# A change to a kernel

A Trainium2 kernel in raw Bass. Each change is traced through the code before it is run; then its result is given, and at the end why.

## The inputs

From the reference program:

~~~python
kernel_name = 'mk_early_fusion_d4_tok_img1024_r4_9e746f'
~~~

The reference program's inputs, by name, type and shape:

~~~text
x: float32 [16, 3, 96, 96]
txt: float32 [16, 77, 256]
L0_tok_W1: float32 [768, 256]
L0_tok_b1: float32 [256]
L0_tok_W2: float32 [256, 256]
L0_tok_b2: float32 [256]
L0_attn_W_dt: float32 [256, 256]
L0_attn_b_dt: float32 [256]
L0_attn_W_B: float32 [16, 256]
L0_attn_W_C: float32 [16, 256]
L0_attn_D_param: float32 [256]
L0_attn_A_log: float32 [256, 16]
L0_attn_gamma: float32 [256]
L0_attn_beta: float32 [256]
L0_ffn_gate_w: float32 [15, 256]
L0_ffn_fc1_w: float32 [15, 512, 256]
L0_ffn_fc1_b: float32 [15, 512]
L0_ffn_geglu_mult: float32 [15, 256]
L0_ffn_fc2_w: float32 [15, 256, 256]
L0_ffn_fc2_b: float32 [15, 256]
L0_ffn_s_fc1_w: float32 [1024, 256]
L0_ffn_s_fc1_b: float32 [1024]
L0_ffn_s_geglu_mult: float32 [512]
L0_ffn_s_fc2_w: float32 [256, 512]
L0_ffn_s_fc2_b: float32 [256]
L1_attn_W_f: float32 [768, 256]
L1_attn_b_f: float32 [768]
L1_attn_W_down: float32 [256, 384]
L1_ffn_W_fc: float32 [1024, 256]
L1_ffn_ln_w: float32 [1024]
L1_ffn_ln_b: float32 [1024]
L1_ffn_W_proj: float32 [256, 1024]
L2_attn_W_theta: float32 [64, 256]
L2_attn_W_phi: float32 [64, 256]
L2_attn_W_g: float32 [256, 256]
L2_ffn_w_gate: float32 [1024, 256]
L2_ffn_w_up: float32 [1024, 256]
L2_ffn_w_down: float32 [256, 1024]
L3_attn_params: float32 [16, 136]
L3_attn_Wv: float32 [256, 256]
L3_attn_bv: float32 [256]
L3_attn_Wo: float32 [256, 256]
L3_attn_bo: float32 [256]
L3_ffn_w_router: float32 [256, 8]
L3_ffn_w1: float32 [8, 256, 1024]
L3_ffn_b1: float32 [8, 1024]
L3_ffn_w2: float32 [8, 1024, 256]
L3_ffn_b2: float32 [8, 256]
~~~

## The kernel

This version passes the check below. Parts that the changes do not touch are left out, as marked.

~~~python
import numpy as np
import concourse.bass as bass
from concourse import mybir
from contextlib import ExitStack
F32 = mybir.dt.float32
F16 = mybir.dt.float16
I32 = mybir.dt.int32
U32 = mybir.dt.uint32
ALU = mybir.AluOpType
ACT = mybir.ActivationFunctionType
AX = mybir.AxisListType
NB = 16
L = 113
LP = 36
D = 256
KC = D // 128
GB = 4
NG = NB // GB
GT = GB * L
T = NB * L
WS = 64.0
ROWS = ((0, 112), (112, 1))
EPS = 1e-5
def wait_alone(eng, core, sem, value):
    if not isinstance(value, int):
        value = eng.to_reg(value)
    eng.wait_ge(core.gate, 1)
    eng.wait_ge(sem, value)
# ... lines 29 to 31 left out
    def step(self, ins):
        ins.then_inc(self.sem, 1)
        self.n += 1
        self.eng.wait_ge(self.sem, self.base + self.n)
# ... lines 36 to 41 left out
    def sb(self, name, shape, dt=F32):
        return self.ctx.enter_context(self.nc.sbuf_tensor(f"{self.name}_{name}", shape, dt))
# ... lines 44 to 59 left out
def split_weights(st, core, loads, again=()):
# ... lines 61 to 84 left out
    def sb(self, name, shape, dt=F32):
        return self.ctx.enter_context(self.nc.sbuf_tensor(name, shape, dt, side="right"))
# ... lines 87 to 97 left out
    def high(self, act, n):
        act.wait_ge(self.landed[n], 16)
        act.activation(self.loads[n][2], self.buf[n][:], ACT.Copy, scale=WS).then_inc(self.hi_done, 1)
    def low(self, dve, n):
        dve.wait_ge(self.hi_done, n + 1)
        dve.scalar_tensor_tensor(self.loads[n][3], self.buf[n][:], WS, self.loads[n][2], ALU.mult, ALU.subtract)
# ... lines 104 to 129 left out
        dram, out, scale = self.mats[i]
# ... lines 131 to 151 left out
class SharedWeights:
    FC = 4
    def __init__(self, early):
        FC = self.FC
        self.s1_hi, self.s1_lo = (early.sb(f"shared_{n}", [128, KC, 2 * FC * 128], F16) for n in ("s1_hi", "s1_lo"))
        self.s2_hi, self.s2_lo = (early.sb(f"shared_{n}", [128, FC, D], F16) for n in ("s2_hi", "s2_lo"))
        self.b1 = early.sb("shared_b1", [128, 2 * FC])
        self.b2_hi, self.b2_lo = early.sb("shared_b2_hi", [1, D], F16), early.sb("shared_b2_lo", [1, D], F16)
class GruWeights:
    EC = 3
    def __init__(self, early):
        EC = self.EC
# ... lines 164 to 166 left out
class GeluWeights:
    FC, HF = 8, 1024
# ... lines 169 to 177 left out
class GluWeights:
    FC, HF = 8, 1024
# ... lines 180 to 329 left out
def mm3(pe, out, w_hi, w_lo, x_hi, x_lo, start, stop):
    pe.matmul(out, w_hi, x_hi, start=start, stop=False)
    pe.matmul(out, w_hi, x_lo, start=False, stop=False)
    return pe.matmul(out, w_lo, x_hi, start=False, stop=stop)
# ... lines 334 to 349 left out
def stage_tokens(nc, core, d, m):
    PC = 6
# ... lines 352 to 355 left out
        w1_hi, w1_lo = st.sb("w1_hi", [128, PC, D], F16), st.sb("w1_lo", [128, PC, D], F16)
        w2_hi, w2_lo = st.sb("w2_hi", [128, KC, D], F16), st.sb("w2_lo", [128, KC, D], F16)
        b2_hi, b2_lo = st.sb("b2_hi", [1, D], F16), st.sb("b2_lo", [1, D], F16)
        b1 = st.sb("b1", [128, KC])
# ... lines 360 to 413 left out
                def step(at):
                    copy_tokens(at)
                    mw.low(dve, at)
# ... lines 417 to 472 left out
def stage_features(nc, core, name, src, affine=None, full=None, rows=None):
    with Stage(nc, name) as st:
# ... lines 475 to 484 left out
        with nc.Block() as block:
# ... lines 486 to 522 left out
            def _(act):
                for i in range(NG // 2):
                    for u in range(2):
                        for c in range(KC):
                            cols = bass.ds(i * (2 * GT) + u * GT, GT)
                            act.wait_ge(tp_ready, i * 4 + (u * KC + c + 1))
                            if affine is not None:
                                act.activation(core.xt_hi[:, c, cols], tp[u][c][:, 0:GT], ACT.Identity,
                                               bias=affine[1][:, c:c + 1],
                                               scale=affine[0][:, c:c + 1]).then_inc(hi_done, 1)
# ... lines 533 to 603 left out
def need(eng, sem, value):
    if not isinstance(value, int) or value > 0:
        eng.wait_ge(sem, value)
NS = 16
def stage_ssm_inputs(nc, core, d, ssm):
    with Stage(nc, "ssmin") as st:
# ... lines 610 to 613 left out
        row, low = st.sb("row", [128, 1], I32), st.sb("low", [128, 1])
# ... lines 615 to 627 left out
        with nc.Block() as block:
# ... lines 629 to 655 left out
            def _(act):
# ... lines 657 to 663 left out
                for i in range(NG):
                    for c in range(KC):
                        act.wait_ge(pd_ready, i * 2 + (c + 1))
                        act.activation(az[c][:], pd[c][:, 0:GT], ACT.Abs, bias=b_dt[:, c:c + 1],
                                       scale=1.0 / WS).then_inc(pd_abs, 1)
# ... lines 669 to 707 left out
def stage_ssm_scan(nc, core, ssm):
    R = 4
    UN = KC * NS
    with Stage(nc, "scan") as st:
# ... lines 712 to 714 left out
        pb, py = ([st.ps(f"{n}{j}", [128, 512]) for j in range(2)] for n in ("pb", "py"))
# ... lines 716 to 723 left out
        with nc.Block() as block:
# ... lines 725 to 744 left out
            def _(pe):
# ... lines 746 to 762 left out
                def turn(q, c):
                    pe.wait_ge(y_out, q * KC + (c + 1))
                    need(pe, added, q * KC + c)
                    for j in range(GB):
                        last = pe.transpose(pt[0:L, j, :], yt[c][:, j * L:(j + 1) * L], core.ident[:])
                    last.then_inc(turned, 1)
# ... lines 769 to 784 left out
            def _(act):
                act.wait_ge(zeroed, KC)
                def copy_out(q):
                    for c in range(KC):
                        act.wait_ge(summed, q * UN + (UN - KC + c + 1))
                        need(act, turned, q * KC)
                        act.activation(yt[c][:], py[c][:, 0:GT], ACT.Copy).then_inc(y_out, 1)
                def body(q, behind):
                    cols = bass.ds(q * GT, GT)
                    for n in range(NS):
                        act.wait_ge(c_ready, q * NS + (n + 1))
                        need(act, weighed, q * UN + KC * (n - 1))
                        act.activation(ct[n % 2][:], pc[:, 0:GT], ACT.Copy).then_inc(c_copied, 1)
                        for c in range(KC):
                            u = n * KC + c
                            need(act, scanned, q * UN + (u + 1 - KC))
                            act.activation(abar[c][:, 0:GT].rearrange("p (b t) -> p b t", t=L)[:, :, 1:L],
                                           ssm.dt[:, c, cols].rearrange("p (b t) -> p b t", t=L)[:, :, 1:L],
                                           ACT.Exp, scale=ssm.a[:, c * NS + n:c * NS + n + 1]).then_inc(decay, 1)
# ... lines 804 to 808 left out
            def _(dve):
                for c in range(KC):
                    dve.memset(abar[c][:, 0:GT].rearrange("p (b t) -> p b t", t=L)[:, :, 0:1], 0.0).then_inc(zeroed, 1)
                def add_y(q, c):
                    dve.wait_ge(turned, q * KC + (c + 1))
# ... lines 814 to 838 left out
class At:
    def __init__(self, i, c, n=4):
        self.i, self.c, self.n, self.j = i, c, n, i * n + c
    def of(self, depth):
        return self.c % depth, self.i * (self.n // depth) + self.c // depth
    def __add__(self, k):
        return At(self.i, self.c + k, self.n)
def steps(eng, n, body):
    for c in range(n % 4):
        body(At(0, c))
    with eng.Fori(0, n // 4) as i:
        for c in range(4):
            body(At(i, n % 4 + c))
PACK = 6
class Moe:
    def __init__(self, name, experts, picks, in_chunks, hid_chunks, gelu, mult, norm):
        self.name, self.E, self.K, self.NF, self.FH = name, experts, picks, in_chunks, hid_chunks
        self.gelu, self.mult, self.norm = gelu, mult, norm
# ... lines 857 to 859 left out
        self.halves = 2 if KC * in_chunks * 128 > 1024 else 1
        self.steps = experts * self.halves
    def buffers(self, nc, ctx, weights):
        def sb(name, shape, dt, ctx=ctx):
            return ctx.enter_context(nc.sbuf_tensor(f"{self.name}_{name}", shape, dt))
        self.b1 = sb("b1", [128, self.E, self.NF], F32)
        self.router_hi, self.router_lo = (sb(n, [128, KC * self.E], F16) for n in ("router_hi", "router_lo"))
        self.b2_hi, self.b2_lo = (sb(n, [self.E, D], F16) for n in ("b2_hi", "b2_lo"))
        self.weight, self.slot = sb("weight", [L, NB, self.K], F32), sb("slot", [128, NB, self.K], U32)
        self.ids, self.expert = sb("ids", [128, self.blocks], U32), sb("expert", [1, self.blocks], I32)
        self.packed = sb("packed", [1, self.words], I32)
        self.w1_hi, self.w1_lo = (sb(n, [128, self.E, KC, self.NF * 128], F16, weights) for n in ("w1_hi", "w1_lo"))
# ... lines 872 to 877 stand in the diff
        self.n1 = KC * m.NF * 128
        self.buf = [st.sb(f"wbuf{p}", [128, (self.n1 + m.FH * D) // m.halves]) for p in range(depth)]
        self.landed, self.hi_done, self.lo_done = ([st.sem(f"w_{n}{p}") for p in range(depth)]
                                                   for n in ("landed", "hi", "lo"))
        self.small, self.ready = st.sem("small_landed"), st.sem("mult_ready")
        self.w1h, self.w1l, self.w2h, self.w2l = (w[:].rearrange("p e k n -> p e (k n)")
                                                  for w in (m.w1_hi, m.w1_lo, m.w2_hi, m.w2_lo))
        if m.mult:
            self.gain = st.sb("gain", [128, m.E, m.FH])
        self.router, self.b2 = st.sb("router", [128, KC * m.E]), st.sb("b2", [m.E, D])
    def parts(self, at, w1, w2):
        m, n1, buf = self.m, self.n1, self.buf[at.of(self.depth)[0]]
        if m.halves == 2:
            half, expert = at.of(2)
            return [((w1, w2)[half][:, bass.ds(expert, 1), :], buf[:], None)]
        e = bass.ds(at.j, 1)
        return [(w1[:, e, :], buf[:, 0:n1], None)] + [
            (w2[:, e, f * D:(f + 1) * D], buf[:, n1 + f * D:n1 + (f + 1) * D],
             self.gain[:, e, f:f + 1].rearrange("p a b -> p (a b)")) for f in range(m.FH)]
    def load_small(self, sp):
# ... lines 898 to 900 left out
        sp.dma_start(m.b1[:], d[m.name + "b1"]).then_inc(self.small, 16)
        sp.dma_start(self.router[:], d[m.name + "router"]).then_inc(self.small, 16)
        sp.dma_start(self.b2[:], d[m.name + "b2"]).then_inc(self.small, 16)
    def load(self, sp, at):
        b, uses = at.of(self.depth)
        sp.wait_ge(self.lo_done[b], uses)
        sp.dma_start(self.buf[b][:].rearrange("p (a n) -> p a n", a=1),
                     self.d[self.m.name + "w"][:, bass.ds(at.j, 1), :]).then_inc(self.landed[b], 16)
    def high(self, act, at):
        b, uses = at.of(self.depth)
        act.wait_ge(self.landed[b], uses * 16 + 16)
        for dst, src, g in self.parts(at, self.w1h, self.w2h):
            ins = act.activation(dst, src.rearrange("p (a n) -> p a n", a=1), ACT.Copy if g is None
                                 else ACT.Identity, scale=WS if g is None else g)
        ins.then_inc(self.hi_done[b], 1)
    def scale_small(self, dve):
# ... lines 917 to 922 left out
        else:
            dve.tensor_scalar(m.b1[:], m.b1[:], WS, None, ALU.mult).then_inc(self.ready, 2)
# ... lines 925 to 928 left out
        dve.scalar_tensor_tensor(m.b2_lo[:], self.b2[:], WS, m.b2_hi[:], ALU.mult,
                                 ALU.subtract).then_inc(self.ready, 1)
        dve.wait_ge(self.ready, 5)
    def low(self, dve, at):
        b, uses = at.of(self.depth)
        dve.wait_ge(self.hi_done[b], uses + 1)
        for (dst, src, g), (hi, _, _) in zip(self.parts(at, self.w1l, self.w2l),
                                             self.parts(at, self.w1h, self.w2h)):
            ins = dve.scalar_tensor_tensor(dst, src.rearrange("p (a n) -> p a n", a=1),
                                           WS if g is None else g, hi, ALU.mult, ALU.subtract)
        ins.then_inc(self.lo_done[b], 1)
def stage_route(nc, core, m, d):
    E, K, N = m.E, m.K, m.blocks
    with Stage(nc, m.name + "r") as st:
# ... lines 943 to 968 left out
        (log_ready, log_out, shifted, exped, masks, hot_ready, counts, blocks_hot, blocks_numbered, lanes_hot, ids_ready,
         comb_done, turned, comb_high, comb_split) = (st.sem(n) for n in (
# ... lines 971 to 980 left out
        with nc.Block() as block:
            @block.gpsimd
            def _(pool):
# ... lines 984 to 1000 left out
                for q in range(NG):
                    pool.wait_ge(blocks_hot, q + 1)
                    g = slice(q * GB, (q + 1) * GB)
                    pool.tensor_tensor(by_seq[:, g, :], by_seq[:, g, :], token[:, g].unsqueeze(2)
                                       .to_broadcast([L, GB, K * N]), ALU.mult).then_inc(blocks_numbered, 1)
            @block.tensor
            def _(pe):
# ... lines 1008 to 1020 left out
                for q in range(NG):
# ... lines 1022 to 1026 left out
                    last.then_inc(turned, 1)
# ... lines 1028 to 1044 left out
            def _(act):
                act.preload_act_table(ACT.Exp)
                act.wait_ge(log_ready, 1)
                act.activation(logit[:], plog[:], ACT.Copy, scale=1.0 / WS).then_inc(log_out, 1)
                act.wait_ge(shifted, 1)
                act.activation(prob[:], part[:], ACT.Exp).then_inc(exped, 1)
                for q in range(NG):
                    act.wait_ge(turned, q + 1)
                    act.activation(comb_hi[:, q * GT:(q + 1) * GT], pcomb[q % 2][:, 0:GT],
                                   ACT.Copy).then_inc(comb_high, 1)
            @block.vector
            def _(dve):
# ... lines 1057 to 1061 left out
                dve.tensor_tensor(part[:], logit[:], over_e(top[:]), ALU.subtract).then_inc(shifted, 1)
# ... lines 1063 to 1066 left out
                for b in range(NB):
                    ins = dve.max(vals[:, b, :], prob[:, b, :])
                ch.step(ins)
                for b in range(NB):
                    ins = dve.max_index(idx[:, b, :], vals[:, b, :], prob[:, b, :])
                ch.step(ins)
                ch.step(dve.tensor_copy(idxf[:], idx[:]))
                for k in range(K):
                    ins = dve.tensor_tensor(hot[k][:], iota_e[:].unsqueeze(1).to_broadcast([L, NB, E]),
# ... lines 1076 to 1096 left out
                def split_comb(q):
                    dve.wait_ge(comb_high, q + 1)
                    dve.tensor_tensor(comb_lo[:, q * GT:(q + 1) * GT], pcomb[q % 2][:, 0:GT],
                                      comb_hi[:, q * GT:(q + 1) * GT], ALU.subtract).then_inc(comb_split, 1)
# ... lines 1101 to 1114 left out
                ch.step(dve.tensor_tensor(base[:], bend[:], nblk[:], ALU.subtract))
                ch.step(dve.tensor_tensor(run[:], run[:], tot[:], ALU.subtract))
# ... lines 1117 to 1134 left out
                    add_bias(q * 2 + 1)
                ch.step(dve.tensor_tensor(past[:], bend[0:1, :].unsqueeze(1).to_broadcast([1, N, E]),
                                          iota_n[0:1, :].unsqueeze(2).to_broadcast([1, N, E]), ALU.is_le))
                dve.wait_ge(places, 1 + PACK)
                numbers = owner[:].rearrange("p w c -> p (w c)")[:, 0:N]
                ch.step(dve.tensor_reduce(out=numbers, in_=past[:], op=ALU.add, axis=AX.X))
                ch.step(dve.tensor_scalar(owner[:], owner[:], E - 1.0, None, ALU.min))
                dve.tensor_copy(m.expert[:], numbers)
                ch.step(dve.tensor_tensor(place[:], place[:], owner[:], ALU.mult))
                ch.step(dve.tensor_reduce(out=word[:], in_=place[:], op=ALU.add, axis=AX.X))
                ch.step(dve.tensor_copy(m.packed[:], word[:]))
                dve.wait_ge(ids_ready, 1)
                ch.step(dve.tensor_copy(m.ids[:], pids[:]))
# ... lines 1148 to 1161 stand in the diff
        py = [st.ps(f"py{p}", [128, 512]) for p in two]
        idx_ready, gathered, turned = ([st.sem(f"{n}{p}") for p in four] for n in ("idx_ready", "gathered", "turned"))
        xb_ready, h_ready, b1_ready, gate_ready, a_ready, hi_ready, lo_ready, y_ready, y_out, stored = (
# ... lines 1165 to 1170 stand in the diff
            @block.gpsimd
            def _(pool):
                if prepare is not None:
                    prepare.on_pool(pool)
                def gather(at):
                    p, before = at.of(4)
                    wait_alone(pool, core, turned[p], before)
                    pool.tensor_copy(idx[p][:], m.ids[:, bass.ds(at.j, 1)]).then_inc(idx_ready[p], 1)
                    wait_alone(pool, core, idx_ready[p], before + 1)
                    pool.indirect_dma_start(xg[p][:], None, m.rows[:, :],
                                            bass.IndirectOffsetOnAxis(ap=idx[p][:, 0:1], axis=0)
                                            ).then_inc(gathered[p], 16)
# ... lines 1183 to 1189 stand in the diff
                    bias(at)
                for n in range(3):
                    gather(At(0, n))
                steps(pool, N - 3, step)
                for n in range(N - 3, N):
                    bias(At(0, n))
            @block.tensor
            def _(pe):
                words = nc.values_load_multi_w_load_instructions(
                    m.packed[0:1, 0:m.words], engines=[mybir.EngineType.PE], min_val=0, max_val=16 ** PACK - 1)[1]
                def expert(n):
# ... lines 1201 to 1323 stand in the diff
                    p, before = at.of(2)
                    sp.wait_ge(y_out[p], before + 1)
                    sp.dma_start(m.out[bass.ds(at.j * 128, 128), :], yo[p][:]).then_inc(stored[p], 16)
                if prepare is not None:
                    prepare.on_sync(sp)
                steps(sp, N, store)
                if prepare is not None:
                    prepare.at_end(sp)
                sp.wait_ge(stored[0], 16 * ((N + 1) // 2))
                sp.wait_ge(stored[1], 16 * (N // 2))
class Combine:
    def __init__(self, st, m):
        self.m = m
        self.got = [[st.sb(f"got{j}{k}", [128, D]) for k in range(m.K)] for j in range(GB)]
        self.gathered = [st.sem(f"gathered{j}") for j in range(GB)]
        self.added, self.picks_added = st.sem("added"), st.sem("picks_added")
    def gather(self, pool, core):
        m = self.m
        for b in range(NB):
# ... lines 1343 to 1345 left out
            for k in range(m.K):
                pool.indirect_dma_start(self.got[j][k][:], None, m.out[:, :],
                                        bass.IndirectOffsetOnAxis(ap=m.slot[:, b, k:k + 1], axis=0)
                                        ).then_inc(self.gathered[j], 16)
    def add(self, dve, core, q, j):
        m = self.m
        dve.wait_ge(self.gathered[j], (q + 1) * (16 * m.K))
        b = bass.ds(q * GB + j, 1)
        for k in range(m.K):
            ins = dve.scalar_tensor_tensor(core.h[:, b, :], self.got[j][k][0:L, :].unsqueeze(1),
                                           m.weight[:, b, k:k + 1].rearrange("p a b -> p (a b)"), core.h[:, b, :],
                                           ALU.mult, ALU.add)
            if k < m.K - 1:
                ins.then_inc(self.picks_added, 1)
                dve.wait_ge(self.picks_added, (q * GB + j) * (m.K - 1) + (k + 1))
        ins.then_inc(self.added, 1)
def stage_combine(nc, core, m, out):
    with Stage(nc, m.name + "c") as st:
        combine = Combine(st, m)
        stored = st.sem("stored")
        rows = out.rearrange("b t d -> t b d")
        with nc.Block() as block:
            @block.sync
            def _(sp):
                for q in range(NG):
                    sp.wait_ge(combine.added, (q + 1) * GB)
                    for r, n in ROWS:
                        sp.dma_start(rows[r:r + n, q * GB:(q + 1) * GB, :],
                                     core.h[r:r + n, q * GB:(q + 1) * GB, :]).then_inc(stored, 16)
                sp.wait_ge(stored, 16 * len(ROWS) * NG)
# ... lines 1376 to 1382 left out
def stage_shared(nc, core, d, m, w, middle):
    FC = w.FC
    with Stage(nc, "shared") as st:
        s1_hi, s1_lo, s2_hi, s2_lo, b1, b2_hi, b2_lo = w.s1_hi, w.s1_lo, w.s2_hi, w.s2_lo, w.b1, w.b2_hi, w.b2_lo
        middle = middle(st)
        two, R = range(2), 3
        gate, a32 = ([st.sb(f"{n}{r}", [128, GT]) for r in range(R)] for n in ("gate", "a32"))
        a_hi, a_lo = ([st.sb(f"{n}{p}", [128, FC, GT], F16) for p in two] for n in ("a_hi", "a_lo"))
# ... lines 1391 to 1393 left out
        x_ready, g_ready, gated, a_ready, hi_ready, lo_ready = (st.sem(n) for n in (
# ... lines 1395 to 1397 left out
        with nc.Block() as block:
# ... lines 1399 to 1405 left out
            def _(pe):
                def features(q):
                    cols = slice(q * GT, (q + 1) * GT)
                    for f in range(FC):
                        n = q * FC + f
                        if n >= R:
                            pe.wait_ge(a_ready, n - R + 1)
# ... lines 1413 to 1418 left out
                def outputs(q):
                    pe.wait_ge(lo_ready, q * FC + FC)
# ... lines 1421 to 1437 left out
            def _(act):
                def high(q, f):
                    n = q * FC + f
                    act.wait_ge(a_ready, n + 1)
                    if f == 0 and q >= 2:
                        act.wait_ge(o_ready[0], (q - 1) * 2)
                        act.wait_ge(o_ready[1], (q - 1) * 2)
                    act.activation(a_hi[q % 2][:, f, :], a32[n % R][:], ACT.Copy).then_inc(hi_ready, 1)
                for q in range(NG):
                    for f in range(FC):
                        n = q * FC + f
                        act.wait_ge(g_ready, n + 1)
                        if n >= R:
                            act.wait_ge(a_ready, n - R + 1)
                        act.activation(gate[n % R][:], pg[n % R][:, 0:GT], ACT.Gelu, bias=b1[:, FC + f:FC + f + 1],
                                       scale=1.0 / WS).then_inc(gated, 1)
# ... lines 1454 to 1458 left out
            def _(dve):
                def low(q, f):
                    n = q * FC + f
                    dve.wait_ge(hi_ready, n + 1)
                    dve.tensor_tensor(a_lo[q % 2][:, f, :], a32[n % R][:], a_hi[q % 2][:, f, :],
                                      ALU.subtract).then_inc(lo_ready, 1)
                    combine.add(dve, core, q, f)
# ... lines 1466 to 1488 left out
def stage_gru(nc, core, d, w, late):
    EC = w.EC
    LS = L + 1
    with Stage(nc, "gru") as st:
        wf_hi, wf_lo, wd_hi, wd_lo, bf, nbf = w.wf_hi, w.wf_lo, w.wd_hi, w.wd_lo, w.bf, w.nbf
        late = late(st)
        two = range(2)
# ... lines 1496 to 1501 left out
        k_ready, x_ready, sig_ready, sum_ready, drive_ready, scanned, hi_ready, lo_ready = (
# ... lines 1503 to 1505 left out
        N = NG * EC
        unit = lambda n: divmod(n, EC)
        groups = lambda t: t.rearrange("p (b t) -> p b t", t=L)
        with nc.Block() as block:
# ... lines 1510 to 1545 left out
            def _(act):
                act.wait_ge(edges, 4)
                def gates(n):
# ... lines 1549 to 1551 left out
                    act.activation(keep[p][:, :, 1:LS], groups(pk[p][:, 0:GT]), ACT.Sigmoid, bias=nbf[:, e:e + 1],
                                   scale=-1.0 / WS)
                    act.activation(zg[p][:], pk[p][:, 0:GT], ACT.Sigmoid, bias=bf[:, e:e + 1], scale=1.0 / WS)
                    act.wait_ge(x_ready, n + 1)
                    act.activation(sx[p][:], px[p][:, 0:GT], ACT.Sigmoid, bias=bf[:, EC + e:EC + e + 1],
                                   scale=1.0 / WS)
                    act.activation(rx[p][:], px[p][:, 0:GT], ACT.Relu, bias=bf[:, EC + e:EC + e + 1],
                                   scale=1.0 / WS).then_inc(sig_ready, 1)
# ... lines 1560 to 1613 left out
def stage_bit_gelu(nc, core, d, w):
    FC, HF = 8, 1024
    wq, wp, lnw, lnb = w.wq, w.wp, w.lnw, w.lnb
    with Stage(nc, "bgm") as st:
        two = range(2)
# ... lines 1619 to 1623 left out
        a_hi, a_lo = ([st.sb(f"{n}{p}", [128, FC, GT], F16) for p in two] for n in ("a_hi", "a_lo"))
        ph = [st.ps(f"ph{p}", [L, HF]) for p in two]
# ... lines 1626 to 1628 left out
        h_ready, gelu_done, stats, aggr, normed = (st.sem(n) for n in (
            "h_ready", "gelu_done", "stats", "aggr", "normed"))
        eps_added = st.sem("eps_added")
        t_ready, hi_ready, full_ready, lo_ready = (st.sem(n) for n in (
# ... lines 1633 to 1645 left out
        with nc.Block() as block:
# ... lines 1647 to 1654 left out
            def _(pe):
                def hidden(q, u, j):
                    p = j % 2
                    need(pe, gelu_done, q * GB + (j - 1))
                    tok = bass.ds(q * GT + j * L, L)
                    for s in range(2):
                        n = 0
                        for k in range(KC):
                            for x in (core.xt_hi, core.xt_lo):
                                last = pe.matmul(ph[p][:, s * 512:(s + 1) * 512], x[:, k, tok],
                                                 wq[:, k, s * 512:(s + 1) * 512], start=n == 0, stop=n == 3)
                                n += 1
                    last.then_inc(h_ready, 1)
# ... lines 1668 to 1687 left out
            def _(act):
                def hidden(q, u, j):
                    p = j % 2
                    act.wait_ge(h_ready, q * GB + (j + 1))
                    need(act, normed, q * GB + (j - 1))
                    act.activation(g[p][:], ph[p][:], ACT.Gelu).then_inc(gelu_done, 1)
                def features(q, u, f):
# ... lines 1695 to 1699 left out
                    act.activation(full[f % 2][:], pt[f % 2][:, 0:GT], ACT.Identity, bias=lnb[:, f:f + 1],
                                   scale=lnw[:, f:f + 1]).then_inc(full_ready, 1)
# ... lines 1702 to 1706 left out
                def hidden(q, u, j):
                    p, n = j % 2, q * GB + j
                    if j == 0:
                        need(dve, t_ready, q * FC - FC)
                    dve.wait_ge(gelu_done, n + 1)
                    need(dve, pow_ready, n)
                    dve.bn_stats(six[:, 0, :], g[p][:, 0:512])
                    dve.bn_stats(six[:, 1, :], g[p][:, 512:1024]).then_inc(stats, 1)
                    wait_alone(dve, core, stats, n + 1)
                    dve.bn_aggr(mv[:], six[:].rearrange("p a n -> p (a n)")).then_inc(aggr, 1)
                    dve.wait_ge(aggr, n + 1)
                    dve.tensor_scalar(mv[:, 1:2], mv[:, 1:2], EPS, None, ALU.add).then_inc(eps_added, 1)
# ... lines 1719 to 1750 left out
        two = range(2)
# ... lines 1752 to 1838 left out
def stage_bit_glu(nc, core, d, w):
    FC, HF = 8, 1024
# ... lines 1841 to 1912 left out
                    def turn(at):
                        p, uses = at.of(2)
                        pe.wait_ge(quant, at.j + 1)
                        need(pe, copied[p], uses)
                        for f in range(FC):
                            last = pe.transpose(pt[p][:, f, 0:L], qi[p][:, f * 128:(f + 1) * 128],
                                                core.ident16[0:L, 0:L])
                        last.then_inc(t_ready[p], 1)
# ... lines 1921 to 1938 left out
                    def step(at):
                        halves(at.j + 1)
                        turn(at)
                        down(at + -1)
# ... lines 1943 to 1978 left out
                    def step(at, behind):
                        (p, before), j = at.of(2), at.j
                        for s_ in range(2):
                            dve.wait_ge(silu_done, j * 2 + (s_ + 1))
                            dve.scalar_tensor_tensor(gu[p][:, s_ * 512:(s_ + 1) * 512], pu[s_][:],
                                                     deq[:, bass.ds(j, 1), 1:2].rearrange("p a n -> p (a n)"),
                                                     s[s_][:], ALU.mult, ALU.mult).then_inc(gu_done, 1)
                        if behind:
                            add(at + -2)
                        dve.wait_ge(gu_done, j * 2 + 2)
                        ch = Chain(dve, chain_sem, j * 5)
                        ch.step(dve.tensor_reduce(out=amax[p][:], in_=gu[p][:], op=ALU.max, axis=AX.X,
                                                  apply_absolute_value=True))
                        ch.step(dve.tensor_scalar(amax[p][:], amax[p][:], 1e-5, None, ALU.max))
                        need(dve, o_free[p], before)
                        dve.tensor_scalar(dq[p][:], amax[p][:], scales[0:L, 2:3], 1.0 / 127.0, ALU.mult, ALU.mult)
                        ch.step(dve.reciprocal(sc[p][:], amax[p][:]))
                        ch.step(dve.tensor_scalar(sc[p][:], sc[p][:], 127.0, None, ALU.mult))
                        ch.step(dve.tensor_scalar(gu[p][:], gu[p][:], sc[p][:], MAGIC, ALU.mult, ALU.add))
                        need(dve, t_ready[p], before)
                        dve.tensor_scalar(qi[p][:], gu[p][:], MAGIC, 127.0, ALU.subtract, ALU.min).then_inc(quant, 1)
# ... lines 2000 to 2019 left out
        two = range(2)
# ... lines 2021 to 2155 left out
                def turn(at, now, ahead1, ahead2, behind):
                    j, p = at.j, at.c % 2
                    if now:
                        second_pass(j, p, 0)
                    if ahead1:
                        first_pass(j + 1, 1 - p, 0)
                    if now:
                        second_pass(j, p, 2)
                    if now:
                        weigh_v(j, p, 0)
                        weigh_v(j, p, 1)
                    if behind:
                        project_out(j - 1)
                    if ahead1:
                        first_pass(j + 1, 1 - p, 2)
                    if ahead2:
                        project_u(j + 2)
                    if ahead1:
                        project_v(j + 1)
                    if ahead1:
                        turn_peaks(j + 1)
                    if now:
                        weigh_v(j, p, 2)
                        weigh_v(j, p, 3)
# ... lines 2180 to 2211 left out
                def turn(at, now, ahead1, ahead2, behind):
                    j, p = at.j, at.c % 2
                    if now:
                        exponential(j, 0)
                        exponential(j, 1)
                        round_prob(j, 0)
                        round_prob(j, 1)
                        if isinstance(j, int) and j == 0:
                            act.wait_ge(ones_set, 4)
                        take_v(j)
                    if behind:
                        take_o(j - 1)
                    if now:
                        exponential(j, 2)
                        exponential(j, 3)
                        round_prob(j, 2)
                        round_prob(j, 3)
                        if isinstance(j, int) and j == 0:
                            act.wait_ge(mw.ready, 2)
                        mw.high(act, at)
                    if ahead2:
                        take_q(j + 2)
                    if ahead1:
                        take_qm(j + 1)
# ... lines 2236 to 2288 left out
                def turn(at, now, ahead1, ahead2, behind):
                    j, p = at.j, at.c % 2
                    if behind:
                        normalize(j - 1)
                    if now:
                        split_v(j)
                    if ahead1:
                        maxima(j + 1, 1 - p, 0)
                        maxima(j + 1, 1 - p, 1)
                    if behind:
                        split_o(j - 1)
                    if behind:
                        add(j - 1)
                    if ahead1:
                        maxima(j + 1, 1 - p, 2)
                        maxima(j + 1, 1 - p, 3)
                        repeat_peaks(j + 1, 1 - p)
                    if ahead2:
                        split_u(j + 2, p)
                    if ahead1:
                        split_peaks(j + 1, 1 - p)
                    if now:
                        mw.low(dve, at)
# ... lines 2312 to 2315 left out
        sb = lambda n, s, dt=F32: ctx.enter_context(nc.sbuf_tensor(f"ssm_{n}", s, dt))
# ... lines 2317 to 2330 left out
        core = Core()
        def sb(name, shape, dt=F32):
            return ctx.enter_context(nc.sbuf_tensor(name, shape, dt))
        core.h = sb("h", [L, NB, D])
        core.xt_hi, core.xt_lo = sb("xt_hi", [128, KC, T], F16), sb("xt_lo", [128, KC, T], F16)
        core.ident, core.ident16 = sb("ident", [128, 128]), sb("ident16", [128, 128], F16)
        core.ones16, core.eps = sb("ones16", [128, 128], F16), sb("eps", [128, 1])
        core.mean, core.rstd = sb("mean", [L, NB]), sb("rstd", [L, NB])
        core.gate = nc.alloc_semaphore("gate", Stage.available.pop(0))
# ... lines 2340 to 2389 left out
def kmajor(w):
    K, N = w.shape
# ... lines 2392 to 2465 left out
~~~

## The check

Each version is built for the chip and then run in the instruction-level simulator with its race detector on. The run must end, and the outputs must be finite and agree with the reference within bounds. A version can fail by a data race, a semaphore race, a deadlock, NaN or inf, wrong values, a read of memory that it has not written, or a refusal by the build. The simulator fills memory that was never written with NaN and refuses most reads of bytes that still belong to an earlier tile.

## Change 1, to the kernel above

~~~diff
--- before.py
+++ after.py
@@ -872,6 +872,14 @@
         self.w2_hi, self.w2_lo = (sb(n, [128, self.E, self.FH, D], F16, weights) for n in ("w2_hi", "w2_lo"))
         self.rows = nc.dram_tensor(f"{self.name}_rows", [T, D], F32, kind="Internal").ap()
         self.out = nc.dram_tensor(f"{self.name}_out", [self.blocks * 128, D], F32, kind="Internal").ap()
+    def first(self, e, k, f):
+        at, n = 2 * (k * self.NF + f) * 128, KC * self.NF * 256
+        return [w[:].rearrange("p e k n -> p (e k n)").bitcast(mybir.dt.uint8)[:, bass.ds(e * n + at, 256)].bitcast(F16)
+                for w in (self.w1_hi, self.w1_lo)]
+    def second(self, e, f):
+        at, n = 2 * f * D, self.FH * 2 * D
+        return [w[:].rearrange("p e f n -> p (e f n)").bitcast(mybir.dt.uint8)[:, bass.ds(e * n + at, 2 * D)].bitcast(F16)
+                for w in (self.w2_hi, self.w2_lo)]
 class MoeWeights:
     def __init__(self, st, m, d, depth):
         self.m, self.d, self.depth = m, d, depth
@@ -1148,14 +1156,14 @@
 def stage_experts(nc, core, m, prepare=None):
     N, NF, FH = m.blocks, m.NF, m.FH
     with Stage(nc, m.name + "x") as st:
-        two, four = range(2), range(4)
+        two, three, four = range(2), range(3), range(4)
         idx = [st.sb(f"idx{p}", [128, 1], U32) for p in four]
         xg = [st.sb(f"xg{p}", [128, D]) for p in four]
         xb = [st.sb(f"xb{p}", [128, 2 * KC, 128], F16) for p in two]
         b1 = [st.sb(f"b1{p}", [128, 1, NF]) for p in two]
         gate = [st.sb(f"gate{p}", [128, FH, 128]) for p in two] if m.gelu else None
         act32 = [st.sb(f"a{p}", [128, FH, 128]) for p in two]
-        a_hi, a_lo = ([st.sb(f"{n}{p}", [128, FH, 128], F16) for p in two] for n in ("ah", "al"))
+        a_hi, a_lo = ([st.sb(f"{n}{r}", [128, FH, 128], F16) for r in three] for n in ("ah", "al"))
         yo = [st.sb(f"yo{p}", [128, D]) for p in two]
         pt = [st.ps(f"pt{p}", [128, 1024], F16) for p in two]
         ph = [st.ps(f"ph{p}", [128, NF, 128]) for p in two]
@@ -1165,6 +1173,7 @@
             [st.sem(f"{n}{p}") for p in two] for n in (
                 "xb_ready", "h_ready", "b1_ready", "gate_ready", "a_ready", "hi_ready", "lo_ready", "y_ready",
                 "y_out", "stored"))
+        taken = a_ready if m.gelu else lo_ready
         if prepare is not None:
             prepare = prepare(st)
         with nc.Block() as block:
@@ -1183,7 +1192,7 @@
                 def bias(at):
                     p, before = at.of(2)
                     e = pool.value_load(m.expert[0:1, bass.ds(at.j, 1)], min_val=0, max_val=m.E - 1)
-                    wait_alone(pool, core, lo_ready[p], before)
+                    wait_alone(pool, core, taken[p], before)
                     pool.tensor_copy(b1[p][:], m.b1[:, bass.ds(e, 1), :]).then_inc(b1_ready[p], 1)
                 def step(at):
                     gather(at + 3)
@@ -1201,123 +1210,141 @@
                     e = (words[n // PACK] >> (4 * (n % PACK))) & 15
                     return nc.s_assert_within(e, 0, m.E - 1, skip_runtime_bounds_check_because=
                                               "the router's stage bounds each number by the last expert")
-                def turn(at):
-                    (p, before), (q, uses) = at.of(2), at.of(4)
-                    pe.wait_ge(gathered[q], uses * 16 + 16)
-                    need(pe, xb_ready[p], before)
+                def turn(n):
+                    p, q = n % 2, n % 4
+                    pe.wait_ge(gathered[q], n // 4 * 16 + 16)
+                    need(pe, xb_ready[p], n // 2)
                     for c in range(2 * KC):
                         last = pe.transpose(pt[p][:, c * 128:(c + 1) * 128],
                                             xg[q][:].bitcast(F16)[:, c * 128:(c + 1) * 128], core.ident16[:])
                     last.then_inc(turned[q], 1)
-                def first(at, e):
-                    p, before = at.of(2)
-                    pe.wait_ge(xb_ready[p], before + 1)
-                    need(pe, lo_ready[p], before)
+                def first(n, e):
+                    p = n % 2
+                    pe.wait_ge(xb_ready[p], n // 2 + 1)
+                    need(pe, taken[p], n // 2)
                     for f in range(NF):
                         for k in range(KC):
-                            w = [w[:, bass.ds(e, 1), k, f * 128:(f + 1) * 128].rearrange("p a n -> p (a n)")
-                                 for w in (m.w1_hi, m.w1_lo)]
-                            last = mm3(pe, ph[p][:, f, :], w[0], w[1], xb[p][:, k, :], xb[p][:, KC + k, :],
+                            last = mm3(pe, ph[p][:, f, :], *m.first(e, k, f), xb[p][:, k, :], xb[p][:, KC + k, :],
                                        k == 0, k == KC - 1)
                     last.then_inc(h_ready[p], 1)
-                def second(at, e):
-                    p, before = at.of(2)
-                    need(pe, y_out[p], before)
-                    pe.wait_ge(hi_ready[p], before + 1)
-                    pe.wait_ge(lo_ready[p], before + 1)
+                def second(n, e):
+                    p, r = n % 2, n % 3
+                    need(pe, y_out[p], n // 2)
+                    pe.wait_ge(hi_ready[p], n // 2 + 1)
+                    pe.wait_ge(lo_ready[p], n // 2 + 1)
                     for f in range(FH):
-                        w = [w[:, bass.ds(e, 1), f, :].rearrange("p a n -> p (a n)") for w in (m.w2_hi, m.w2_lo)]
-                        last = mm3(pe, py[p][:, 0:D], a_hi[p][:, f, :], a_lo[p][:, f, :], w[0], w[1],
+                        last = mm3(pe, py[p][:, 0:D], a_hi[r][:, f, :], a_lo[r][:, f, :], *m.second(e, f),
                                    f == 0, f == FH - 1)
                     last.then_inc(y_ready[p], 1)
-                turn(At(0, 0))
-                turn(At(0, 1))
-                ahead = expert(0)
-                first(At(0, 0), ahead)
+                e = [None] * N
+                turn(0)
+                turn(1)
+                e[0] = expert(0)
+                first(0, e[0])
+                turn(2)
+                e[1] = expert(1)
+                first(1, e[1])
                 for n in range(N):
-                    e = ahead
+                    if n + 3 < N:
+                        turn(n + 3)
                     if n + 2 < N:
-                        turn(At(0, n + 2))
-                    if n + 1 < N:
-                        ahead = expert(n + 1)
-                        first(At(0, n + 1), ahead)
-                    second(At(0, n), e)
+                        e[n + 2] = expert(n + 2)
+                        first(n + 2, e[n + 2])
+                    second(n, e[n])
                     if prepare is not None:
                         prepare.on_tensor(pe, n)
             @block.scalar
             def _(act):
-                def take_tokens(at):
-                    (p, before), (q, uses) = at.of(2), at.of(4)
-                    act.wait_ge(turned[q], uses + 1)
-                    need(act, h_ready[p], before)
+                def take_tokens(n):
+                    p = n % 2
+                    act.wait_ge(turned[n % 4], n // 4 + 1)
+                    need(act, h_ready[p], n // 2)
                     act.activation(xb[p][:].rearrange("p c n -> p (c n)"), pt[p][:, 0:2 * KC * 128],
                                    ACT.Copy).then_inc(xb_ready[p], 1)
-                def hidden(at):
-                    p, before = at.of(2)
-                    act.wait_ge(h_ready[p], before + 1)
-                    act.wait_ge(b1_ready[p], before + 1)
+                def take_gate(n):
+                    p = n % 2
+                    act.wait_ge(h_ready[p], n // 2 + 1)
+                    act.wait_ge(b1_ready[p], n // 2 + 1)
+                    need(act, a_ready[p], n // 2)
+                    for f in range(FH):
+                        ins = act.activation(gate[p][:, f, :], ph[p][:, FH + f, :], ACT.Gelu,
+                                             bias=b1[p][:, 0, FH + f:FH + f + 1], scale=1.0 / WS)
+                    ins.then_inc(gate_ready[p], 1)
+                def high(n):
+                    p, r = n % 2, n % 3
+                    if n >= 3:
+                        act.wait_ge(y_ready[(n - 3) % 2], (n - 3) // 2 + 1)
                     if m.gelu:
-                        need(act, a_ready[p], before)
-                        for f in range(FH):
-                            ins = act.activation(gate[p][:, f, :], ph[p][:, FH + f, :], ACT.Gelu,
-                                                 bias=b1[p][:, 0, FH + f:FH + f + 1], scale=1.0 / WS)
-                        ins.then_inc(gate_ready[p], 1)
-                        act.wait_ge(a_ready[p], before + 1)
-                        need(act, y_ready[p], before)
-                        act.activation(a_hi[p][:], act32[p][:], ACT.Copy).then_inc(hi_ready[p], 1)
-                    else:
-                        need(act, y_ready[p], before)
-                        for f in range(FH):
-                            ins = act.activation(a_hi[p][:, f, :], ph[p][:, f, :], ACT.Relu,
-                                                 bias=b1[p][:, 0, f:f + 1])
-                        ins.then_inc(hi_ready[p], 1)
-                def step(at):
-                    take_tokens(at + 2)
-                    hidden(at + 1)
-                take_tokens(At(0, 0))
-                take_tokens(At(0, 1))
-                hidden(At(0, 0))
-                for n in range(N - 2):
-                    step(At(0, n))
+                        act.wait_ge(a_ready[p], n // 2 + 1)
+                        act.activation(a_hi[r][:], act32[p][:], ACT.Copy).then_inc(hi_ready[p], 1)
+                        return
+                    act.wait_ge(h_ready[p], n // 2 + 1)
+                    act.wait_ge(b1_ready[p], n // 2 + 1)
+                    for f in range(FH):
+                        ins = act.activation(a_hi[r][:, f, :], ph[p][:, f, :], ACT.Relu, bias=b1[p][:, 0, f:f + 1])
+                    ins.then_inc(hi_ready[p], 1)
+                take_tokens(0)
+                take_tokens(1)
+                if m.gelu:
+                    take_gate(0)
+                    take_tokens(2)
+                    high(0)
+                    take_gate(1)
+                else:
+                    high(0)
+                    take_tokens(2)
+                    high(1)
+                for n in range(N):
+                    if m.gelu and n + 1 < N:
+                        high(n + 1)
+                    if n + 3 < N:
+                        take_tokens(n + 3)
+                    if n + 2 < N:
+                        take_gate(n + 2) if m.gelu else high(n + 2)
                     if prepare is not None:
                         prepare.on_scalar(act, n)
-                hidden(At(0, N - 1))
             @block.vector
             def _(dve):
-                def hidden(at):
-                    p, before = at.of(2)
+                def product(n):
+                    p = n % 2
                     if m.gelu:
-                        dve.wait_ge(gate_ready[p], before + 1)
-                        need(dve, hi_ready[p], before)
-                        for f in range(FH):
+                        dve.wait_ge(gate_ready[p], n // 2 + 1)
+                    else:
+                        dve.wait_ge(h_ready[p], n // 2 + 1)
+                        dve.wait_ge(b1_ready[p], n // 2 + 1)
+                    need(dve, hi_ready[p], n // 2)
+                    for f in range(FH):
+                        if m.gelu:
                             ins = dve.scalar_tensor_tensor(act32[p][:, f, :], ph[p][:, f, :], b1[p][:, 0, f:f + 1],
                                                            gate[p][:, f, :], ALU.add, ALU.mult)
-                        ins.then_inc(a_ready[p], 1)
-                    else:
-                        dve.wait_ge(hi_ready[p], before + 1)
-                        for f in range(FH):
+                        else:
                             ins = dve.tensor_scalar(act32[p][:, f, :], ph[p][:, f, :], b1[p][:, 0, f:f + 1], 0.0,
                                                     ALU.add, ALU.max)
-                        ins.then_inc(a_ready[p], 1)
-                        dve.wait_ge(a_ready[p], before + 1)
-                    dve.wait_ge(hi_ready[p], before + 1)
-                    need(dve, y_ready[p], before)
-                    dve.tensor_tensor(a_lo[p][:], act32[p][:], a_hi[p][:], ALU.subtract).then_inc(lo_ready[p], 1)
-                def output(at):
-                    p, before = at.of(2)
-                    dve.wait_ge(y_ready[p], before + 1)
-                    need(dve, stored[p], before * 16)
+                    ins.then_inc(a_ready[p], 1)
+                def low(n):
+                    p, r = n % 2, n % 3
+                    dve.wait_ge(a_ready[p], n // 2 + 1)
+                    dve.wait_ge(hi_ready[p], n // 2 + 1)
+                    if n >= 3:
+                        dve.wait_ge(y_ready[(n - 3) % 2], (n - 3) // 2 + 1)
+                    dve.tensor_tensor(a_lo[r][:], act32[p][:], a_hi[r][:], ALU.subtract).then_inc(lo_ready[p], 1)
+                def output(n):
+                    p = n % 2
+                    dve.wait_ge(y_ready[p], n // 2 + 1)
+                    need(dve, stored[p], n // 2 * 16)
                     dve.tensor_scalar(yo[p][:], py[p][:, 0:D], 1.0 / (WS * WS), None,
                                       ALU.mult).then_inc(y_out[p], 1)
-                def step(at):
-                    hidden(at + 1)
-                    output(at)
-                hidden(At(0, 0))
-                for n in range(N - 1):
-                    step(At(0, n))
-                    if prepare is not None:
+                for n in range(-2, N):
+                    if m.gelu and 0 <= n + 1 < N:
+                        low(n + 1)
+                    if n + 2 < N:
+                        product(n + 2)
+                        if not m.gelu:
+                            low(n + 2)
+                    if n >= 0:
+                        output(n)
+                    if prepare is not None and n >= 0:
                         prepare.on_vector(dve, n)
-                output(At(0, N - 1))
             @block.sync
             def _(sp):
                 def store(at):
~~~

### Trace

1. The hunks in order.
   - `Moe.first` and `Moe.second` give byte views of `w1_*` and `w2_*`, indexed by expert.
   - `a_hi` and `a_lo` go from two to three buffers.
   - `taken` is `a_ready` with `m.gelu`, else `lo_ready`.
   - Pool's `bias` waits on `taken`.
   - PE takes plain integers, with `first` two blocks ahead and `turn` three ahead.
   - ACT splits into `take_gate` and `high`.
   - DVE splits into `product`, `low` and `output`. The `prepare` hooks now run for all N on ACT and DVE.

2. Do the byte views name the same weights? `w1` is [128, E, KC, NF*128] in F16, so one expert holds KC*NF*256 bytes, which is `n`. Chunk k, f starts at 2*(k*NF+f)*128 and 256 bytes are 128 halves. `w2` has FH*2*D bytes per expert and offset 2*f*D, with length 2*D. Both match the removed slices, and each offset is even. Whether the builder's `bitcast` takes a register offset is not printed.

3. Does `first` two ahead overwrite a live `ph[p]`? For block 2, `need(pe, taken[p], n // 2)` is `taken[0] >= 1`. With gelu, `a_ready[0]` = 1 follows `product(0)`, which waits `gate_ready[0] >= 1`, so both readers of `ph[0]` and `b1[0]` are done. Without gelu, `lo_ready[0]` = 1 follows `low(0)`, which waits both `a_ready` and `hi_ready`. Block 5 asks for 2 on index 1, set by block 3. PE and Pool reuse is ordered.

4. Are the three activation buffers reused safely? Block 3 writes `a_hi[0]` after `y_ready[0] >= 1`, block 0's second matmul. Block 4 writes `a_hi[1]` after `y_ready[1] >= 1`, block 1's. Block 7 waits `y_ready[0] >= 3`, block 4's (0, 2, 4 give 1, 2, 3). `low` carries the same wait. `second(0)` itself waits for `lo_ready[0] >= 1`, so DVE's read of `a_hi[0]` ended too.

5. `act32[p]`: `product(2)` waits `hi_ready[0] >= 1`, so with gelu ACT's read of block 0 is over. In the gelu form DVE's own `low(0)` has no wait on its `lo_ready[0]` before `product(2)`, but `low(1)` waits for `a_ready[1] >= 1`, raised by `product(1)` behind `low(0)`. It precedes it in the queue with `product(1)` and `low(1)` between. The Trainium skill's VectorE page says the next op does not start until the pipe empties; its warning about that drain concerns a read after a write, while this is a write after a read. The read by `low` of what `product` wrote is closed by `dve.wait_ge(a_ready[p], n // 2 + 1)`.

6. Can the new order deadlock with gelu?
   - PE: turn 0, 1; first 0; turn 2; first 1; turn 3; first 2; second 0.
   - ACT: take 0, 1; gate 0; take 2; high 0; gate 1; high 1; take 3; gate 2.
   - DVE: product 0; low 0; product 1; low 1; product 2; output 0.
   - Turn 2 needs `xb_ready[0] >= 1` (take 0). First 2 needs `a_ready[0] >= 1` (product 0). Gate 2 needs h_ready 2 and b1_ready 2, and Pool's `bias(2)` needs `a_ready[0] >= 1`. All earlier events.
   - Middle: high 3 waits for second 0, which follows first 2. Second 2 needs output 0, which DVE issues after product 2.
   - Last: the guards `n + 3 < N` and `n + 2 < N` stop the look-ahead, and DVE's `low(N-1)` falls at n = N-2.

7. The relu form: ACT runs high 0, take 2, high 1, take 3, high 2. DVE runs product 0, low 0, product 1, low 1, product 2, low 2, output 0. High 3 and low 3 wait second 0, which needs only hi/lo of block 0. No cycle appears.

8. What waits went away in the relu form? The old DVE code began `dve.wait_ge(hi_ready[p], before + 1)` and only then read `ph[p]` into `act32`. The new `product` waits `h_ready[p] >= n // 2 + 1`, `b1_ready[p] >= n // 2 + 1` and `hi_ready[p] >= n // 2`. For block 0 the last is zero and is skipped. For block 2 it is 1, given by block 0's `high`.

9. ACT's `high(0)` waits the same `h_ready[0] >= 1` and `b1_ready[0] >= 1`, then reads `ph[0][:, f, :]` for f = 0 onward. DVE's `product(0)` reads `ph[0][:, f, :]` from f = 0 on all 128 partitions. Does any line separate them? `hi_ready[0] >= 1` appears only later, in `low(0)`. Nothing holds `product(0)` until `high(0)` ends. The Trainium skill's PSUM page states that ScalarE and VectorE on one bank and quadrant collide even when both only read, returning an error and wrong data. The bytes here are the same, so the bank is the same. The removed wait was not needed for `act32`; it kept the two readers apart.

10. Does gelu escape? `product` waits `gate_ready[p]`, so ACT has left `ph[p]` by then. ACT's next `take_gate`, on `ph[1-p]`, stands behind `high(n)`, which waits for `product(n)`; NF and the exact bank layout are left out. The relu branch is exposed only if a `Moe` with `gelu` false is built; its constructor calls are left out, though the code keeps that branch.

11. `prepare.on_scalar` now runs two more times and `on_vector` one more. Their bodies are left out. The activation buffers grow by FH*512 bytes per partition, and no total can be formed.

12. The slots, counts and ordering trace clean. The one printed fault is the relu form's simultaneous ACT and DVE reads of one `ph` bank, released by the same two semaphores from block 0 onward. The forecast is a PSUM bank conflict, if the detector treats two reads as such and a relu expert stage is in the model.

Verdict before the run: it fails with a data race (chance of passing: 40 in 100).

### Result

The version failed with a data race.

~~~text
PsumBankConflict: PSUM bank conflict (core 0): DVE READ(m3x_ph0) and the earlier Activation READ(m3x_ph0) both use PSUM bank 2, partitions 0-31, and nothing orders them: the earlier instruction is Activation instruction #1111 and engine DVE is only synchronized with Activation instructions through #1109.
Prior Instruction I-23022 : ACT Activation wait:S[m3x_b1_ready0]>=1 out=[dt.float16@m3x_ah0_set:[[1024, 128], [1, 128]]] in=[dt.float32@m3x_ph0_set:[[1024, 128], [1, 128]], dt.float32@m3x_b10_set:[[8, 128], [1, 1]], 1, 0] func=ActivationFunctionType.Relu 
Current Instruction I-23337 : DVE TensorScalarPtr wait:S[m3x_b1_ready0]>=1 out=[dt.float32@m3x_a0_set:[[1024, 128], [1, 128]]] in=[dt.float32@m3x_ph0_set:[[1024, 128], [1, 128]], dt.float32@m3x_b10_set:[[8, 128], [1, 1]], 0] op0=AluOpType.add reverse0=False op1=AluOpType.max reverse1=False apply_transpose=False is_tensor_scalar_addr=False is_scalar_tensor_tensor=False is_tensor_tensor_scan=False negate_second_output=False 
~~~

## Trying a fix

Step 9 found this fault. The message shows it on `m3x_ph0`, bank 2, partitions 0-31: Activation's Relu (#1111) and DVE's TensorScalarPtr both wait `m3x_b1_ready0`>=1. `product` must wait for this block's `hi_ready[p]`; that wait also covers `h_ready` and `b1_ready`.

~~~diff
--- before.py
+++ after.py
@@ -1311,6 +1311,5 @@
                         dve.wait_ge(gate_ready[p], n // 2 + 1)
                     else:
-                        dve.wait_ge(h_ready[p], n // 2 + 1)
-                        dve.wait_ge(b1_ready[p], n // 2 + 1)
+                        dve.wait_ge(hi_ready[p], n // 2 + 1)
                     need(dve, hi_ready[p], n // 2)
                     for f in range(FH):
~~~

`high(n)` increments `hi_ready[p]` after its last `ph[p]` read, so DVE enters the bank afterwards. No cycle follows: `high(n)` needs only `second(n - 3)` and events before `product(n)`. The other count, `n // 2`, becomes redundant. What remains is the extra `prepare` calls with left-out bodies. They make a hidden second fault possible, but passing is likelier. Chance of passing: 77 in 100.

The patched version passed the check.

The pass confirms the cause: with DVE held behind ACT's `high`, no conflict shows and no second fault appears. The gelu form's `act32` reuse drew no complaint. The count `n // 2` on `hi_ready[p]` is redundant in the relu form; in the gelu form too, `low(n - 2)` has already waited for that count. The patched version was not run on a chip. The patch cures the fault and gives up only the overlap of the relu form's two reads of one `ph[p]`, which was the fault. Three buffers and the look-ahead stay.

## Why change 1 failed

The deciding rule is on the Trainium skill's PSUM page: ScalarE and VectorE may not use one bank and quadrant at the same time, reads included. Before the change, the relu branch opened with `dve.wait_ge(hi_ready[p], before + 1)`, which put DVE's read behind ACT's. The page reports error 1004 and mostly wrong data on trn2, so a chip run in which the reads overlap would be harmed.

The trace in hindsight. The forecast was right, and by the real cause: steps 8 and 9 found it.

Step 7 is false in "which needs only hi/lo of block 0". On the PE queue `second(0)` also stands behind `turn(3)` and `first(2)`, the latter waiting `xb_ready[0] >= 2` and `lo_ready[0] >= 1`; these can be met without it, so no cycle follows.

Step 5 leaned on the pipe emptying, although the VectorE page adds that an op that is not held starts earlier. That same-engine reuse of `act32` also stands in the patched version, which passed: `low(1)`'s wait for `a_ready[1]`, raised by `product(1)` behind `low(0)`, covers it.

The first result settles step 12's doubts: a relu stage exists (`m3x`), and two reads count as a conflict. Steps 10 and 11 met left-out lines.

To carry over. When a change replaces a wait on one reader's completion with waits on the producer, check whether ScalarE and VectorE can now read the same PSUM bank together. Reads by these two engines in one bank and quadrant need an order just as a read by one and a write by the other do.
